# A change to a kernel

A Trainium2 kernel in raw Bass for eight cores. Each change is traced through the code before it is run; then its result is given, and at the end why.

## The inputs

From the reference program:

~~~python
kernel_name = 'mk_macaron_d1_jaxref_1024_b41fd2'
def setup_inputs(seed: int = 0):
    np.random.seed(seed)
    _w = jnp.asarray
    def _L0_attn_setup():
        import jax, jax.numpy as jnp
        import numpy as np
        D = 1024
        H = 16
        DH = D // H
        B, N = (4, 1024)
        key = jax.random.key(seed)
        k0, k1, k2 = jax.random.split(key, 3)
        x = jax.random.normal(k0, (B, N, D), jnp.float32)
        Wkqv = jax.random.normal(k1, (H, D, 2 * D + DH), jnp.float32) * 0.02
        bkqv = jnp.zeros((H, 2 * D + DH), jnp.float32)
        Wp = jax.random.normal(k2, (D, D), jnp.float32) * 0.02
        bp = jnp.zeros((D,), jnp.float32)
        return {'x': x, 'Wkqv': Wkqv, 'bkqv': bkqv, 'Wp': Wp, 'bp': bp}
    _L0_attn_in = _L0_attn_setup()
    def _L0_ffn_setup():
        import jax, jax.numpy as jnp
        import numpy as np
        DM = 1024
        NEXPERTS = 32
        EXPERTSETS = 4
        EXPERTSIZE = 32
        BATCH, SEQ = (4, 2048)
        key = jax.random.key(seed)
        k0, k1, k2, k3 = jax.random.split(key, 4)
        scale = 0.02
        x = jax.random.normal(k0, (BATCH, SEQ, DM), jnp.float32)
        controller = jax.random.normal(k1, (DM, NEXPERTS, EXPERTSETS), jnp.float32) * scale
        f1 = jax.random.normal(k2, (DM, NEXPERTS, EXPERTSETS, EXPERTSIZE), jnp.float32) * scale
        bias = jnp.zeros((NEXPERTS, EXPERTSETS, EXPERTSIZE), jnp.float32)
        f2 = jax.random.normal(k3, (NEXPERTS, EXPERTSETS, EXPERTSIZE, DM), jnp.float32) * scale
        return {'x': x, 'controller': controller, 'f1': f1, 'bias': bias, 'f2': f2}
    _L0_ffn_in = _L0_ffn_setup()
    _d = {
        "L0_attn_x": _L0_attn_in["x"],
        "L0_attn_Wkqv": _L0_attn_in["Wkqv"],
        "L0_attn_bkqv": _L0_attn_in["bkqv"],
        "L0_attn_Wp": _L0_attn_in["Wp"],
        "L0_attn_bp": _L0_attn_in["bp"],
        "L0_ffn_controller": _L0_ffn_in["controller"],
        "L0_ffn_f1": _L0_ffn_in["f1"],
        "L0_ffn_bias": _L0_ffn_in["bias"],
        "L0_ffn_f2": _L0_ffn_in["f2"],
    }
    _x0 = _d["L0_attn_x"]
    _d["L0_attn_x"] = jax.random.normal(jax.random.fold_in(jax.random.key(seed), 1), (8, 2048, 1024), dtype=_x0.dtype)
    del _x0
    return _d
~~~

## The kernel

This version passes the check below. Parts that the changes do not touch are left out, as marked.

~~~python
import contextlib
import numpy as np
import ml_dtypes
import concourse.bass as bass
import concourse.mybir as mybir
from concourse.bass_utils import run_bass_kernel_spmd
F32 = mybir.dt.float32
BF16 = mybir.dt.bfloat16
AF = mybir.ActivationFunctionType
ALU = mybir.AluOpType
AX = mybir.AxisListType.X
N_CORE = 8
T = 2048
D = 1024
H = 16
# ... lines 16 to 22 stand in the diff
    return {0: 32 * ti, 1: 128 + 8 * ti, 2: 160 + 24 * ti}[ph] + k
def _host_consts():
# ... lines 25 to 35 left out
def build_program():
    nc = bass.Bass("TRN2", target_bir_lowering=False,
# ... lines 38 to 44 stand in the diff
    f1 = nc.dram_tensor("f1", [D, NESF], F32, kind="ExternalInput").ap()
    fbias_dc = nc.dram_tensor("fbias_c", [128, 32], F32, kind="ExternalInput").ap()
    f2 = nc.dram_tensor("f2", [NESF, D], F32, kind="ExternalInput").ap()
# ... lines 48 to 56 left out
    stk = contextlib.ExitStack()
    with stk:
        def sem(name):
            return stk.enter_context(nc.semaphore(name))
        s_const = sem("s_const")
        s_ctl = sem("s_ctl")
        s_f1 = sem("s_f1")
        s_fb = sem("s_fb")
# ... lines 65 to 83 stand in the diff
        v_hl = sem("v_hl")
        v_t = sem("v_t")
# ... lines 86 to 94 stand in the diff
        a_ap = sem("a_ap")
        a_ap2 = sem("a_ap2")
        a_rl = sem("a_rl")
# ... lines 98 to 121 stand in the diff
                lnfm=sb(st, "lf" + tag, [128, 4096], BF16),
                updf=sb(st, "up" + tag, [128, 4096], BF16),
                f2sl=[sb(st, f"f2{tag}{i}", [128, 2048], BF16) for i in range(3)],
# ... lines 125 to 133 left out
        ln2_fm = sb(rstk, "ln2_fm", [128, 16384], BF16, side="right")
        p1 = contextlib.ExitStack()
        bufa = ffn_bufs(p1, "a")
# ... lines 137 to 149 stand in the diff
        x1t = sb(p3, "x1t", [128, 4096], F32)
        updf3 = sb(p3, "updf3", [128, 4096], BF16)
        p3.close()
# ... lines 153 to 160 left out
        def ffn_sync(e, ph, b, src, dst):
            if ph == 2:
                e.wait_ge(p_t, tgroup(2, 0, 0))
                e.wait_ge(v_t, tgroup(2, 0, 0))
                e.wait_ge(a_pr, 8 * NT)
                e.wait_ge(s_st, 16 * 2 * NT)
# ... lines 167 to 170 left out
            for ti in range(NT):
                if ti > 0:
                    e.wait_ge(s_st, 16 * (tile_no(ph, ti)))
                    if ph == 0:
                        e.wait_ge(a_ap2, ti)
                e.dma_start(b["xt"][:].rearrange("p (s d) -> p s d", s=4),
                            x4(src)[ti]).then_inc(s_x, 16)
                e.wait_ge(v_t, tgroup(ph, ti, 24))
                e.dma_start(x4(dst)[ti], b["xt"][:].rearrange(
                    "p (s d) -> p s d", s=4)).then_inc(s_st, 16)
# ... lines 181 to 211 stand in the diff
                            x4(xs1)[ti]).then_inc(s_x, 16)
                e.wait_ge(v_t, tgroup(1, ti, 8))
                e.dma_start(x4(xs2)[ti], x1t[:].rearrange(
                    "p (s d) -> p s d", s=4)).then_inc(s_st, 16)
            ffn_sync(e, 2, bufb, xs2, out)
            e.wait_ge(s_st, 16 * 3 * NT)
        def ffn_pool(e, ph, b):
            if ph == 2:
                e.wait_ge(p_t, tgroup(2, 0, 0))
                e.wait_ge(v_t, tgroup(2, 0, 0))
                e.wait_ge(s_st, 16 * 2 * NT)
# ... lines 223 to 236 left out
        def pool_program(e):
            ffn_pool(e, 0, bufa)
            e.wait_ge(p_t, tgroup(0, NT, 0))
# ... lines 240 to 256 stand in the diff
        def transpose4(e, g, src):
            if g >= 2:
                e.wait_ge(v_t, g - 1)
            for q in range(4):
                i = e.transpose(psT[:, 1024 * (g % 2) + 128 * q:
                                    1024 * (g % 2) + 128 * (q + 1)],
                                src(q), ident[:])
# ... lines 264 to 270 stand in the diff
                for c in range(8):
                    transpose4(e, tgroup(ph, ti, 2 * c), lambda q: b["updf"][
# ... lines 273 to 279 left out
                    e.wait_ge(v_t, tgroup(ph, ti, 2 * c + 2))
# ... lines 281 to 321 left out
                if ph == 0:
                    e.wait_ge(a_ap2, ti + 1)
# ... lines 324 to 383 stand in the diff
                    if n >= 4:
                        e.wait_ge(a_pr, n - 3)
# ... lines 386 to 405 left out
        def vstep(i):
            i.then_inc(v_own, 1)
            own["v"] += 1
            return own["v"]
        def ln_dve(e, ph, b, ti, second):
# ... lines 411 to 430 left out
            e.tensor_scalar_add(stat[:, 12:16], stat[:, 12:16], 1e-5).then_inc(v_var, 1)
            e.wait_ge(a_inv, n + 1)
            e.scalar_tensor_tensor(stat[:, 24:28], stat[:, 8:12], -1.0, stat[:, 20:24],
                                   ALU.mult, ALU.mult).then_inc(v_nmi, 1)
        def ffn_dve(e, ph, b):
            for ti in range(NT):
                f = fidx(ph, ti)
                if ti > 0 and ph == 0:
                    e.wait_ge(a_ap2, ti)
# ... lines 440 to 442 left out
                if f > 0:
                    e.wait_ge(p_t, tgroup(ph, ti, 0))
                for s in range(4):
# ... lines 446 to 455 stand in the diff
                    e.wait_ge(p_t, g + 1)
                    e.tensor_copy(b["lnfm"][:, 512 * c: 512 * (c + 1)],
                                  psT[:, 1024 * (g % 2): 1024 * (g % 2) + 512]).then_inc(v_t, 1)
                    g += 1
                    e.wait_ge(p_t, g + 1)
                    e.wait_ge(v_t, g)
                    if 8 * f + c > 0:
                        e.wait_ge(p_lg, 8 * f + c)
                    e.tensor_tensor(b["ln32c"][:], b["lnfm"][:, 512 * c: 512 * (c + 1)],
                                    psT[:, 1024 * (g % 2): 1024 * (g % 2) + 512],
                                    ALU.add).then_inc(v_t, 1)
                e.wait_ge(p_lg, 8 * (f + 1))
# ... lines 468 to 480 stand in the diff
                    e.tensor_tensor(b["mh"][:, 512 * j: 512 * (j + 1)],
                                    b["hs"][:, 512 * (j % 2): 512 * (j % 2) + 512],
                                    bank(1 + j % 2), ALU.mult).then_inc(v_mh, 1)
                for s in range(4):
                    for dhh in range(2):
                        g = tgroup(ph, ti, 16 + 2 * s + dhh)
                        xs = b["xt"][:, 1024 * s + 512 * dhh: 1024 * s + 512 * (dhh + 1)]
                        e.wait_ge(p_t, g + 1)
                        e.tensor_tensor(xs, xs, psT[:, 1024 * (g % 2): 1024 * (g % 2) + 512],
                                        ALU.add).then_inc(v_t, 1)
                if ph == 0:
                    ln_dve(e, ph, b, ti, 1)
                    for c in range(8):
                        g = tgroup(ph, ti, 24 + c)
                        e.wait_ge(p_t, g + 1)
                        e.tensor_copy(ln2_fm[:, 2048 * c + 512 * ti: 2048 * c + 512 * ti + 512],
                                      psT[:, 1024 * (g % 2): 1024 * (g % 2) + 512]).then_inc(v_t, 1)
        def attn_dve(e):
# ... lines 499 to 547 stand in the diff
                for s in range(4):
                    for dhh in range(2):
                        g = tgroup(1, ti, 2 * s + dhh)
                        xs = x1t[:, 1024 * s + 512 * dhh: 1024 * s + 512 * (dhh + 1)]
                        e.wait_ge(p_t, g + 1)
# ... lines 553 to 562 stand in the diff
            ffn_dve(e, 2, bufb)
# ... lines 564 to 567 left out
        def ln_act(e, ph, b, ti, second):
# ... lines 569 to 571 left out
            else:
                e.wait_ge(v_t, tgroup(ph, ti, 24))
# ... lines 574 to 580 stand in the diff
                else:
# ... lines 582 to 585 left out
            e.activation(stat[:, 20:24], stat[:, 16:20], AF.Exp, scale=-0.5).then_inc(a_inv, 1)
            e.wait_ge(v_nmi, n + 1)
        def ffn_act(e, ph, b):
            if ph == 2:
                e.wait_ge(v_t, tgroup(2, 0, 0))
            for ti in range(NT):
# ... lines 592 to 596 left out
                for s in range(4):
# ... lines 598 to 604 stand in the diff
                if ti == 0:
                    e.wait_ge(s_fb, 16 * (1 if ph == 0 else 2))
                for j in range(32):
# ... lines 608 to 611 left out
                    e.activation(b["hs"][:, 512 * (j % 2): 512 * (j % 2) + 512],
                                 bank(3 + j % 2), AF.Relu,
                                 bias=b["fb"][:, j: j + 1]).then_inc(a_rl, 1)
# ... lines 615 to 621 left out
                if ph == 0:
                    ln_act(e, ph, b, ti, 1)
                    for s in range(4):
                        i = e.activation(b["updf"][:, 1024 * s: 1024 * (s + 1)],
                                         b["xt"][:, 1024 * s: 1024 * (s + 1)], AF.Identity,
                                         bias=stat[:, 24 + s: 25 + s],
                                         scale=stat[:, 20 + s: 21 + s])
# ... lines 629 to 666 stand in the diff
                    e.wait_ge(p_o, 8 * ti + db + 1)
                    if ti > 0 and db == 0:
                        e.wait_ge(p_t, tgroup(1, ti, 0))
# ... lines 670 to 676 stand in the diff
            ffn_act(e, 2, bufb)
        blk = stk.enter_context(nc.Block())
# ... lines 679 to 684 left out
def kernel(L0_attn_x, L0_attn_Wkqv, L0_attn_bkqv, L0_attn_Wp, L0_attn_bp,
           L0_ffn_controller, L0_ffn_f1, L0_ffn_bias, L0_ffn_f2):
    x = np.ascontiguousarray(np.asarray(L0_attn_x, dtype=np.float32))
    wkqv_a = np.ascontiguousarray(np.asarray(L0_attn_Wkqv, dtype=np.float32))
    bkqv = np.asarray(L0_attn_bkqv, dtype=np.float32)
    wp_a = np.ascontiguousarray(np.asarray(L0_attn_Wp, dtype=np.float32))
    bp = np.asarray(L0_attn_bp, dtype=np.float32)
    ctrl_a = np.ascontiguousarray(
        np.asarray(L0_ffn_controller, dtype=np.float32).reshape(D, 128))
    f1_a = np.ascontiguousarray(
        np.asarray(L0_ffn_f1, dtype=np.float32).reshape(D, NESF))
# ... lines 696 to 712 stand in the diff
    in_maps = [dict(shared, x=np.ascontiguousarray(x[i])) for i in range(N_CORE)]
    res = run_bass_kernel_spmd(nc, in_maps, core_ids=list(range(N_CORE)))
    return np.stack([np.asarray(r["out"], dtype=np.float32) for r in res.results])
~~~

## The check

Each version is built for the chip and then run in the instruction-level simulator with its race detector on. The run must end, and the outputs must be finite and agree with the reference within bounds. A version can fail by a data race, a semaphore race, a deadlock, NaN or inf, wrong values, a read of memory that it has not written, or a refusal by the build. The simulator fills memory that was never written with NaN and refuses most reads of bytes that still belong to an earlier tile. The race detector takes semaphore waits and drains, with what follows from them, as order. Queue order serves between TensorE's matmuls and transposes, except in the row-tile case below; on another engine it does not order a compute instruction's write after an earlier compute instruction's read, whatever the distance. It also counts as data races, when nothing orders them, two engines on one PSUM bank and 32-partition quadrant, reads included; two matmuls from different row tiles of one tiling mode into one bank and quadrant; and two Pool instructions in which different Q7 cores both read or both write the same 16 partitions, the cores being counted from each operand's start partition. A wait on an engine's compute instruction covers its earlier compute instructions. Most reads of SBUF or PSUM bytes last written under another tensor's name are refused, padding included.

## Change 1, to the kernel above

~~~diff
--- before.py
+++ after.py
@@ -16,7 +16,39 @@
 NT = 4
 NESF = 4096
 OF = 2112
-GROUPS = [(0, 512), (512, 512), (1024, 512), (1536, 512), (2048, 64)]
+NSTEP = 16 * H
+ORDER = [3, 15, 0, 14, 1, 13, 2, 12, 4, 11, 5, 10, 6, 9, 7, 8]
+def runs(first, n, longest):
+    out = []
+    for i in range(n):
+        if out and (first + i) % 6 and out[-1][1] < longest:
+            out[-1][1] += 1
+        else:
+            out.append([i, 1])
+    return out
+def banks_of(qb):
+    return (qb + 4) // 4
+def ring_starts():
+    n, pieces = 0, 0
+    m0, q0, v0, s0, sc, ex = [], [], [], [], [], [0]
+    scores = 0
+    for h in range(H):
+        m0.append(n)
+        n += 16
+        q0.append(n)
+        n += 32
+        v0.append(n)
+        n += 16 if h % 2 == 0 else 0
+        for p in range(16):
+            nb = banks_of(ORDER[p])
+            s0.append(n)
+            sc.append(scores)
+            scores += nb
+            pieces += len(runs(n, nb, 2))
+            ex.append(pieces)
+            n += nb
+    return m0, q0, v0, s0, sc, ex
+RM, RQ, RV, RS, SCORES, PIECES = ring_starts()
 def ln_index(ph, ti, second):
     return 2 * ti + second if ph == 0 else 8 + ti
 def tgroup(ph, ti, k):
@@ -38,7 +70,13 @@
                    detect_race_conditions=False)
     x_in = nc.dram_tensor("x", [T, D], F32, kind="ExternalInput").ap()
     wkqv = nc.dram_tensor("wkqv", [H, D, OF], F32, kind="ExternalInput").ap()
-    bkqv_c = nc.dram_tensor("bkqv_c", [128, H * 17], F32, kind="ExternalInput").ap()
+    wqT = nc.dram_tensor("wqT", [H, D, D], F32, kind="ExternalInput").ap()
+    wkT = nc.dram_tensor("wkT", [H, D, D], F32, kind="ExternalInput").ap()
+    wv = nc.dram_tensor("wv", [D, D], F32, kind="ExternalInput").ap()
+    bkqv = nc.dram_tensor("bkqv", [H, OF], F32, kind="ExternalInput").ap()
+    bv_r = nc.dram_tensor("bv_r", [1, D], F32, kind="ExternalInput").ap()
+    bqT = nc.dram_tensor("bqT", [128, 8 * H], F32, kind="ExternalInput").ap()
+    bkT = nc.dram_tensor("bkT", [128, 8 * H], F32, kind="ExternalInput").ap()
     wp = nc.dram_tensor("wp", [D, D], F32, kind="ExternalInput").ap()
     bp_c = nc.dram_tensor("bp_c", [128, 8], F32, kind="ExternalInput").ap()
     ctrl = nc.dram_tensor("ctrl", [D, 128], F32, kind="ExternalInput").ap()
@@ -65,19 +103,26 @@
         s_x = sem("s_x")
         s_f2 = [sem(f"s_f2{i}") for i in range(3)]
         s_st = sem("s_st")
-        s_w = [sem(f"s_w{i}") for i in range(5)]
-        s_vt = sem("s_vt")
-        s_pt = sem("s_pt")
+        s_wqk = sem("s_wqk")
+        s_nat = [sem(f"s_nat{i}") for i in range(4)]
+        s_bq = sem("s_bq")
+        s_bk = sem("s_bk")
+        s_wv = sem("s_wv")
+        s_row = sem("s_row")
+        s_pt = [sem(f"s_pt{i}") for i in range(4)]
+        s_sa = sem("s_sa")
         s_wp = sem("s_wp")
         p_t = sem("p_t")
         p_lg = sem("p_lg")
         p_h = sem("p_h")
         p_f2 = sem("p_f2")
-        p_pj = sem("p_pj")
-        p_sc = sem("p_sc")
+        p_m = sem("p_m")
+        p_q = sem("p_q")
+        p_v = sem("p_v")
+        p_s = sem("p_s")
         p_av = sem("p_av")
+        p_c = sem("p_c")
         p_o = sem("p_o")
-        v_init = sem("v_init")
         v_own = sem("v_own")
         v_var = sem("v_var")
         v_nmi = sem("v_nmi")
@@ -86,9 +131,13 @@
         v_lg = sem("v_lg")
         v_perm = sem("v_perm")
         v_mh = sem("v_mh")
-        v_kv = sem("v_kv")
-        v_mx = sem("v_mx")
-        v_nrm = sem("v_nrm")
+        v_c = sem("v_c")
+        v_m = sem("v_m")
+        v_nat = sem("v_nat")
+        v_wc = sem("v_wc")
+        v_v = sem("v_v")
+        v_nm = sem("v_nm")
+        v_o = sem("v_o")
         a_own = sem("a_own")
         a_sq = sem("a_sq")
         a_inv = sem("a_inv")
@@ -98,24 +147,23 @@
         a_ev = sem("a_ev")
         a_q = sem("a_q")
         a_ex = sem("a_ex")
-        a_o = sem("a_o")
         a_pr = sem("a_pr")
         def sb(st, name, shape, dt, **k):
             return st.enter_context(nc.sbuf_tensor(name, shape, dt, **k))
         ident = sb(stk, "ident", [128, 128], BF16)
         mneg = sb(stk, "mneg", [128, 128], F32)
-        bkqv_sb = sb(stk, "bkqv_sb", [128, H * 17], F32)
-        bkqvq_sb = sb(stk, "bkqvq_sb", [128, H * 17], F32)
         bp_sb = sb(stk, "bp_sb", [128, 8], F32)
-        sqscr = sb(stk, "sqscr", [128, 2048], F32)
         stat = sb(stk, "stat", [128, 32], F32)
-        smx = sb(stk, "smx", [128, 16], F32)
         psF = stk.enter_context(nc.psum_tensor("psF", [128, 3072], F32))
-        psT = stk.enter_context(nc.psum_tensor("psT", [128, 2048], BF16))
+        pst = contextlib.ExitStack()
+        psT = pst.enter_context(nc.psum_tensor("psT", [128, 2048], BF16))
+        pst.close()
+        psO = stk.enter_context(nc.psum_tensor("psO", [128, 1024], F32))
         def bank(b, w=512, off=0):
             return psF[:, 512 * b + off: 512 * b + off + w]
         def ffn_bufs(st, tag):
             return dict(
+                sq=sb(st, "sq" + tag, [128, 2048], F32),
                 f1=sb(st, "f1" + tag, [128, 32768], BF16),
                 mh=sb(st, "mh" + tag, [128, 16384], BF16),
                 xt=sb(st, "xt" + tag, [128, 4096], F32),
@@ -137,13 +185,30 @@
         p1.close()
         sa = sb(rstk, "sa", [128, 16384], BF16, side="right")
         p2 = contextlib.ExitStack()
-        Qb = sb(p2, "Qb", [128, 16384], BF16)
-        Kb = sb(p2, "Kb", [128, 16384], BF16)
-        Vfm = sb(p2, "Vfm", [128, 2048], BF16)
-        Vtm = sb(p2, "Vtm", [128, 2048], BF16)
-        Pst = [sb(p2, f"Pst{i}", [128, 2048], BF16) for i in range(2)]
-        PTs = sb(p2, "PTs", [128, 2048], BF16)
-        wsl = [sb(p2, f"wsl{i}", [128, 4096], BF16) for i in range(5)]
+        wq_sb = sb(p2, "wq_sb", [128, 8192], BF16)
+        wk_sb = sb(p2, "wk_sb", [128, 8192], BF16)
+        M_sb = sb(p2, "M_sb", [128, 8192], BF16)
+        Q_sb = sb(p2, "Q_sb", [128, 16384], BF16)
+        V_sb = sb(p2, "V_sb", [128, 2048], BF16)
+        wv_sb = sb(p2, "wv_sb", [128, 8 * 130], BF16)
+        stg = sb(p2, "stg", [128, 2048], BF16)
+        P_sb = [sb(p2, f"P_sb{i}", [128, 2048 if i % 2 else 1024], BF16) for i in range(4)]
+        PT_sb = [sb(p2, f"PT_sb{i}", [128, 2048 if i % 2 else 1024], BF16) for i in range(4)]
+        nat = [sb(p2, f"nat{i}", [128, 1024], BF16) for i in range(4)]
+        bq_row = sb(p2, "bq_row", [128, 1024], F32)
+        bk_row = sb(p2, "bk_row", [128, 1024], F32)
+        bv_row = sb(p2, "bv_row", [128, 1024], F32)
+        bqT_sb = sb(p2, "bqT_sb", [128, 8 * H], F32)
+        bkT_sb = sb(p2, "bkT_sb", [128, 8 * H], F32)
+        ones = sb(p2, "ones", [128, 128], F32)
+        c_sb = sb(p2, "c_sb", [128, H], F32)
+        u_sb = sb(p2, "u_sb", [128, 16], F32)
+        w_sb = sb(p2, "w_sb", [128, 16], F32)
+        t_sb = sb(p2, "t_sb", [128, 32], F32)
+        mxv = sb(p2, "mxv", [128, 16], F32)
+        nmx = sb(p2, "nmx", [128, 8], F32)
+        smx = sb(p2, "smx", [128, 16], F32)
+        lsum = sb(p2, "lsum", [128, 8], F32)
         p2.close()
         p3 = contextlib.ExitStack()
         wp_sb = sb(p3, "wp_sb", [128, 8192], BF16)
@@ -181,31 +246,31 @@
         def sync_program(e):
             e.dma_start(ident[:], c_ident).then_inc(s_const, 16)
             e.dma_start(mneg[:], c_mneg).then_inc(s_const, 16)
-            e.dma_start(bkqv_sb[:], bkqv_c).then_inc(s_const, 16)
             e.dma_start(bp_sb[:], bp_c).then_inc(s_const, 16)
             ffn_sync(e, 0, bufa, x_in, xs1)
-            for h in range(H):
-                e.wait_ge(v_kv, 36 * (h + 1))
-                if h > 0:
-                    e.wait_ge(p_av, 16 * h)
-                    e.wait_ge(s_pt, 16 * 16 * h)
+            e.wait_ge(p_t, tgroup(0, NT, 0))
+            e.wait_ge(v_t, tgroup(0, NT, 0))
+            e.wait_ge(a_ap2, NT)
+            e.wait_ge(s_st, 16 * NT)
+            e.dma_start(bv_row[:], bv_r[0, :].partition_broadcast(128)).then_inc(s_row, 16)
+            e.dma_start(bqT_sb[:], bqT).then_inc(s_row, 16)
+            e.dma_start(bkT_sb[:], bkT).then_inc(s_row, 16)
+            for k in range(NSTEP):
+                n = ORDER[k % 16] + 1
+                e.wait_ge(a_ex, PIECES[k + 1])
+                if k >= 4:
+                    e.wait_ge(p_av, k - 3)
                 e.dma_start_transpose(
-                    Vtm[:].rearrange("p (i q) -> p i q", i=16),
-                    Vfm[:].rearrange("p (i k) -> p i k", i=16)).then_inc(s_vt, 16)
-                for qb in range(16):
-                    n = qb + 1
-                    k = 16 * h + qb
-                    e.wait_ge(v_nrm, k + 1)
-                    if k > 0:
-                        e.wait_ge(p_av, k)
-                        e.wait_ge(s_pt, 16 * k)
-                    e.wait_ge(s_vt, 16 * (h + 1))
+                    PT_sb[k % 4][:, 0: 128 * n].rearrange("p (i q) -> p i q", i=n),
+                    P_sb[k % 4][:, 0: 128 * n].rearrange("p (i k) -> p i k", i=n)
+                ).then_inc(s_pt[k % 4], 16)
+                if k % 32 == 31:
+                    hp = k // 32
+                    e.wait_ge(v_o, k + 1)
                     e.dma_start_transpose(
-                        PTs[:, 0: 128 * n].rearrange("p (i q) -> p i q", i=n),
-                        Pst[qb % 2][:, 0: 128 * n].rearrange(
-                            "p (i k) -> p i k", i=n)).then_inc(s_pt, 16)
-            e.wait_ge(p_av, 16 * H)
-            e.wait_ge(a_o, 16 * H)
+                        sa[:, 2048 * hp: 2048 * (hp + 1)].rearrange("p (i q) -> p i q", i=16),
+                        stg[:].rearrange("p (i k) -> p i k", i=16)).then_inc(s_sa, 16)
+            e.wait_ge(s_sa, 16 * 8)
             for ti in range(NT):
                 e.wait_ge(s_st, 16 * tile_no(1, ti))
                 e.dma_start(x1t[:].rearrange("p (s d) -> p s d", s=4),
@@ -240,17 +305,54 @@
             e.wait_ge(v_t, tgroup(0, NT, 0))
             e.wait_ge(a_ap2, NT)
             e.wait_ge(s_st, 16 * NT)
+            nn = 0
+            def natural(col, h):
+                nonlocal nn
+                for c in range(8):
+                    if nn >= 4:
+                        e.wait_ge(v_nat, nn - 3)
+                    e.dma_start(nat[nn % 4][:], wkqv[h, 128 * c: 128 * (c + 1),
+                                                     col: col + 1024]).then_inc(s_nat[nn % 4], 16)
+                    nn += 1
+            def head_weights(h):
+                if h > 0:
+                    e.wait_ge(p_m, 16 * h)
+                e.dma_start(wq_sb[:].rearrange("p (c i) -> p c i", c=8),
+                            wqT[h].rearrange("(c p) i -> p c i", p=128)).then_inc(s_wqk, 16)
+                e.dma_start(wk_sb[:].rearrange("p (c i) -> p c i", c=8),
+                            wkT[h].rearrange("(c p) i -> p c i", p=128)).then_inc(s_wqk, 16)
+            def value_weights(g):
+                if g > 0:
+                    e.wait_ge(p_v, 16 * g)
+                e.dma_start(wv_sb[:].rearrange("p (c n) -> p c n", c=8)[:, :, 0:128],
+                            wv.rearrange("(c p) n -> p c n", p=128)[
+                                :, :, 128 * g: 128 * (g + 1)]).then_inc(s_wv, 16)
+            def key_row(h):
+                if h > 0:
+                    e.wait_ge(v_nat, nn)
+                e.dma_start(bk_row[:], bkqv[h, 0:1024].partition_broadcast(128)
+                            ).then_inc(s_bk, 16)
+            head_weights(0)
+            e.dma_start(bq_row[:], bkqv[0, 1024:2048].partition_broadcast(128)).then_inc(s_bq, 16)
+            natural(0, 0)
+            for h in range(2):
+                key_row(h)
+                natural(1024, h)
+            value_weights(0)
             for h in range(H):
-                for g in range(5):
-                    g0, gw = GROUPS[g]
-                    if h > 0:
-                        e.wait_ge(p_pj, 68 * (h - 1) + (16 * (g + 1) if g < 4 else 68))
-                        e.wait_ge(s_w[g], 16 * h)
-                    e.dma_start(wsl[g][:, 0:8 * gw].rearrange("p (c e) -> p c e", c=8),
-                                wkqv[h].rearrange("(c p) e -> p c e", p=128)[
-                                    :, :, g0:g0 + gw]).then_inc(s_w[g], 16)
-            e.wait_ge(p_av, 16 * H)
-            e.wait_ge(a_o, 16 * H)
+                if h + 1 < H:
+                    e.wait_ge(v_nat, nn)
+                    e.dma_start(bq_row[:], bkqv[h + 1, 1024:2048].partition_broadcast(128)
+                                ).then_inc(s_bq, 16)
+                    natural(0, h + 1)
+                if h + 2 < H:
+                    key_row(h + 2)
+                    natural(1024, h + 2)
+                if h % 2 == 1 and h + 1 < H:
+                    value_weights((h + 1) // 2)
+                if h + 1 < H:
+                    head_weights(h + 1)
+            e.wait_ge(s_sa, 16 * 8)
             e.dma_start(wp_sb[:].rearrange("p (c d) -> p c d", c=8),
                         wp.rearrange("(c p) d -> p c d", p=128)).then_inc(s_wp, 16)
             ffn_pool(e, 2, bufb)
@@ -264,7 +366,7 @@
             i.then_inc(p_t, 1)
         def ffn_pe(e, ph, b):
             f = fidx(ph, 0)
-            e.wait_ge(s_const, 64)
+            e.wait_ge(s_const, 48)
             for ti in range(NT):
                 f = fidx(ph, ti)
                 e.wait_ge(v_hl, 4 * (f + 1))
@@ -324,60 +426,103 @@
                     for c in range(8):
                         transpose4(e, tgroup(ph, ti, 24 + c), lambda q: b["updf"][
                             :, 1024 * q + 128 * c: 1024 * q + 128 * (c + 1)])
-        SET = [[0, 1, 2, 3], [3, 4, 5, 0]]
+        def ring_release(n):
+            h = max(i for i in range(H) if RM[i] <= n)
+            if n < RQ[h]:
+                return v_m, 16 * h + n - RM[h] + 1
+            if n < RV[h]:
+                return a_q, 32 * h + n - RQ[h] + 1
+            if n < RS[16 * h]:
+                return v_v, 16 * (h // 2) + n - RV[h] + 1
+            k = max(i for i in range(16 * h, 16 * h + 16) if RS[i] <= n)
+            r = runs(RS[k], banks_of(ORDER[k % 16]), 2)
+            piece = max(i for i in range(len(r)) if r[i][0] <= n - RS[k])
+            return a_ex, PIECES[k] + piece + 1
         def attn_pe(e):
+            def take(n):
+                if n >= 6:
+                    e.wait_ge(*ring_release(n - 6))
+                return n % 6
+            def values(k):
+                n = ORDER[k % 16] + 1
+                c0 = 64 * ((k // 16) % 2)
+                e.wait_ge(s_pt[k % 4], 16 * (k // 4 + 1))
+                if k >= 2:
+                    e.wait_ge(v_o, k - 1)
+                for i2 in range(n):
+                    i = e.matmul(psO[:, 512 * (k % 2): 512 * (k % 2) + 64],
+                                 PT_sb[k % 4][:, 128 * i2: 128 * (i2 + 1)],
+                                 V_sb[:, 128 * i2 + c0: 128 * i2 + c0 + 64],
+                                 start=(i2 == 0), stop=(i2 == n - 1))
+                i.then_inc(p_av, 1)
             e.wait_ge(v_t, tgroup(0, NT, 0))
             e.wait_ge(a_ev, 2 * NT)
+            e.wait_ge(v_c, 1)
+            for c in range(8):
+                i = e.matmul(psO[:, 0:H], ones[:], bqT_sb[:, H * c: H * (c + 1)],
+                             start=(c == 0), stop=(c == 7))
+            i.then_inc(p_c, 1)
+            e.wait_ge(v_c, 2)
             for h in range(H):
-                for j in range(17):
-                    g, jj = min(j // 4, 4), j % 4
-                    gw = GROUPS[g][1]
-                    m = 128 if j < 16 else 64
-                    for ts in range(4):
-                        if ts == 0 and jj == 0:
-                            e.wait_ge(s_w[g], 16 * (h + 1))
-                        if j == 0 and h > 0:
-                            e.wait_ge(a_o, 16 * h)
-                        elif 0 < j <= 8:
-                            e.wait_ge(v_kv, 36 * h + 4 * (j - 1) + ts + 1)
-                        elif j > 8:
-                            e.wait_ge(a_q, 32 * h + 4 * (j - 9) + ts + 1)
+                e.wait_ge(s_wqk, 32 * (h + 1))
+                for ib in range(8):
+                    for jh in range(2):
+                        b = take(RM[h] + 2 * ib + jh)
                         for c in range(8):
-                            i = e.matmul(
-                                psF[0:m, 512 * ts: 512 * ts + 512],
-                                wsl[g][:, gw * c + 128 * jj: gw * c + 128 * jj + m],
-                                ln2_fm[:, 2048 * c + 512 * ts: 2048 * c + 512 * (ts + 1)],
-                                start=(c == 0), stop=(c == 7))
-                        i.then_inc(p_pj, 1)
-                e.wait_ge(v_kv, 36 * (h + 1))
-                e.wait_ge(a_q, 32 * (h + 1))
-                for qb in range(16):
-                    k = 16 * h + qb
-                    st = SET[qb % 2]
-                    W = 128 * (qb + 1)
-                    nb = (W + 511) // 512
-                    if k > 1:
-                        e.wait_ge(a_o, k - 1)
-                    for c in range(8):
-                        for i2 in range(nb):
-                            kw = min(512, W - 512 * i2)
-                            i = e.matmul(
-                                bank(st[i2], kw),
-                                Qb[:, 2048 * c + 128 * qb: 2048 * c + 128 * (qb + 1)],
-                                Kb[:, 2048 * c + 512 * i2: 2048 * c + 512 * i2 + kw],
-                                start=(c == 0), stop=(c == 7))
-                    i.then_inc(p_sc, 1)
-                    e.wait_ge(s_pt, 16 * (k + 1))
-                    for i2 in range(qb + 1):
-                        i = e.matmul(
-                            psF[0:64, 512 * st[1]: 512 * st[1] + 128],
-                            Vtm[:, 128 * i2: 128 * i2 + 64],
-                            PTs[:, 128 * i2: 128 * (i2 + 1)],
-                            start=(i2 == 0), stop=(i2 == qb))
-                    i.then_inc(p_av, 1)
+                            i = e.matmul(bank(b),
+                                         wq_sb[:, 1024 * c + 128 * ib: 1024 * c + 128 * (ib + 1)],
+                                         wk_sb[:, 1024 * c + 512 * jh: 1024 * c + 512 * (jh + 1)],
+                                         start=(c == 0), stop=(c == 7))
+                        i.then_inc(p_m, 1)
+                    if h > 0 and 1 <= ib <= 3:
+                        values(16 * h - 4 + ib)
+                for ts in range(4):
+                    for jb in range(8):
+                        if ts == 0:
+                            e.wait_ge(v_m, 16 * h + (15 if jb < 4 else 16))
+                        b = take(RQ[h] + 8 * ts + jb)
+                        for c in range(8):
+                            i = e.matmul(bank(b),
+                                         M_sb[:, 1024 * c + 128 * jb: 1024 * c + 128 * (jb + 1)],
+                                         ln2_fm[:, 2048 * c + 512 * ts: 2048 * c + 512 * (ts + 1)],
+                                         start=(c == 0), stop=(c == 7))
+                        i.then_inc(p_q, 1)
+                if h % 2 == 0:
+                    e.wait_ge(v_wc, h // 2 + 1)
+                    e.wait_ge(s_wv, 16 * (h // 2 + 1))
+                    for tb in range(16):
+                        b = take(RV[h] + tb)
+                        for c in range(8):
+                            i = e.matmul(bank(b, 130),
+                                         ln2_fm[:, 2048 * c + 128 * tb: 2048 * c + 128 * (tb + 1)],
+                                         wv_sb[:, 130 * c: 130 * (c + 1)],
+                                         start=(c == 0), stop=(c == 7))
+                        i.then_inc(p_v, 1)
+                for p in range(16):
+                    k = 16 * h + p
+                    qb = ORDER[p]
+                    if p == 0:
+                        e.wait_ge(a_q, 32 * h + 8)
+                    elif p == 1:
+                        e.wait_ge(a_q, 32 * (h + 1))
+                    for i2 in range(banks_of(qb)):
+                        kw = min(512, 128 * (qb + 1) - 512 * i2)
+                        b = take(RS[k] + i2)
+                        for c in range(8):
+                            i = e.matmul(bank(b, kw),
+                                         Q_sb[:, 2048 * c + 128 * qb: 2048 * c + 128 * (qb + 1)],
+                                         ln2_fm[:, 2048 * c + 512 * i2: 2048 * c + 512 * i2 + kw],
+                                         start=(c == 0), stop=(c == 7))
+                        i.then_inc(p_s, 1)
+                    if p >= 3:
+                        if p == 3 and h % 2 == 0:
+                            e.wait_ge(v_v, 16 * (h // 2 + 1))
+                        values(k - 3)
+            for k in range(NSTEP - 3, NSTEP):
+                values(k)
         def proj_pe(e):
             e.wait_ge(s_wp, 16)
-            e.wait_ge(a_o, 16 * H)
+            e.wait_ge(s_sa, 16 * 8)
             for ti in range(NT):
                 for db in range(8):
                     n = 8 * ti + db
@@ -446,10 +591,10 @@
                     half = (s % 2) * 1024
                     up = b["updf"][:, 1024 * s: 1024 * (s + 1)]
                     e.wait_ge(a_ap, 4 * f + s + 1)
-                    w = vstep(e.tensor_copy(up, sqscr[:, half: half + 1024]))
+                    w = vstep(e.tensor_copy(up, b["sq"][:, half: half + 1024]))
                     e.wait_ge(v_own, w)
                     e.tensor_tensor(b["mh"][:, 1024 * s: 1024 * (s + 1)],
-                                    sqscr[:, half: half + 1024], up,
+                                    b["sq"][:, half: half + 1024], up,
                                     ALU.subtract).then_inc(v_hl, 1)
                 for c in range(8):
                     g = tgroup(ph, ti, 2 * c)
@@ -468,13 +613,13 @@
                 e.wait_ge(s_ctl, 48 * (1 if ph == 0 else 2))
                 w = vstep(e.tensor_tensor(b["lg"][:], bank(0), b["tie"][:], ALU.add))
                 e.wait_ge(v_own, w)
-                w = vstep(e.reduce_max(sqscr[:, 0:16].rearrange("p (g o) -> p g o", o=1),
+                w = vstep(e.reduce_max(b["sq"][:, 0:16].rearrange("p (g o) -> p g o", o=1),
                                        b["lg"][:].rearrange("p (g t) -> p g t", g=16), AX))
                 e.wait_ge(v_own, w)
                 for g in range(16):
                     i = e.tensor_single_scalar(b["perm"][:, 32 * g: 32 * (g + 1)],
                                                b["lg"][:, 32 * g: 32 * (g + 1)],
-                                               sqscr[:, g: g + 1], ALU.is_equal)
+                                               b["sq"][:, g: g + 1], ALU.is_equal)
                 i.then_inc(v_perm, 1)
                 for j in range(32):
                     e.wait_ge(a_rl, 32 * f + j + 1)
@@ -499,49 +644,104 @@
             e.wait_ge(p_t, tgroup(0, NT, 0))
             e.wait_ge(a_ap2, NT)
             e.wait_ge(s_st, 16 * NT)
-            zero = vstep(e.memset(Vfm[64:128, :], 0.0))
-            e.wait_ge(v_own, zero)
+            w = vstep(e.memset(ones[:], 1.0))
+            e.wait_ge(s_row, 48)
+            e.wait_ge(v_own, w)
+            e.scalar_tensor_tensor(bqT_sb[:], bqT_sb[:], 1.0 / 32.0, bkT_sb[:],
+                                   ALU.mult, ALU.mult).then_inc(v_c, 1)
+            nn = 0
+            def natural(row, to):
+                nonlocal nn
+                for c in range(8):
+                    e.wait_ge(s_nat[nn % 4], 16 * (nn // 4 + 1))
+                    e.scalar_tensor_tensor(nat[nn % 4][:], nat[nn % 4][:], 1.0 / 32.0, row[:],
+                                           ALU.mult, ALU.mult,
+                                           accum_out=to[:, c: c + 1]).then_inc(v_nat, 1)
+                    nn += 1
+            def query_bias(h):
+                e.wait_ge(s_bq, 16 * (h + 1))
+                natural(bq_row, u_sb[:, 8 * (h % 2): 8 * (h % 2) + 8])
+            def key_bias(h):
+                e.wait_ge(s_bk, 16 * (h + 1))
+                natural(bk_row, w_sb[:, 8 * (h % 2): 8 * (h % 2) + 8])
+            def output(k):
+                qb, h = ORDER[k % 16], k // 16
+                np_ = PIECES[k + 1] - PIECES[k]
+                if k % 32 == 0 and k > 0:
+                    e.wait_ge(s_sa, 16 * (k // 32))
+                e.wait_ge(a_ex, PIECES[k + 1])
+                w = vstep(e.reduce_sum(lsum[:, k % 4: k % 4 + 1],
+                                       smx[:, 4 * (k % 4): 4 * (k % 4) + np_], AX))
+                e.wait_ge(v_own, w)
+                w = vstep(e.reciprocal(lsum[:, 4 + k % 4: 5 + k % 4], lsum[:, k % 4: k % 4 + 1]))
+                e.wait_ge(p_av, k + 1)
+                e.wait_ge(v_own, w)
+                e.tensor_scalar_mul(stg[:, 128 * qb + 64 * (h % 2): 128 * qb + 64 * (h % 2) + 64],
+                                    psO[:, 512 * (k % 2): 512 * (k % 2) + 64],
+                                    lsum[:, 4 + k % 4: 5 + k % 4]).then_inc(v_o, 1)
+            e.wait_ge(p_c, 1)
+            e.tensor_copy(c_sb[:], psO[:, 0:H]).then_inc(v_c, 1)
+            query_bias(0)
+            key_bias(0)
+            key_bias(1)
             for h in range(H):
-                for j in range(8):
-                    for ts in range(4):
-                        e.wait_ge(p_pj, 68 * h + 4 * j + ts + 1)
-                        e.tensor_scalar_add(
-                            Kb[:, 2048 * j + 512 * ts: 2048 * j + 512 * (ts + 1)], bank(ts),
-                            bkqv_sb[:, 17 * h + j: 17 * h + j + 1]).then_inc(v_kv, 1)
-                if h > 0:
-                    e.wait_ge(s_vt, 16 * h)
-                for ts in range(4):
-                    e.wait_ge(p_pj, 68 * h + 64 + ts + 1)
-                    e.tensor_scalar_add(
-                        Vfm[0:64, 512 * ts: 512 * (ts + 1)],
-                        psF[0:64, 512 * ts: 512 * ts + 512],
-                        bkqv_sb[0:64, 17 * h + 16: 17 * h + 17]).then_inc(v_kv, 1)
-                for qb in range(16):
-                    k = 16 * h + qb
-                    par = qb % 2
-                    st = SET[par]
-                    W = 128 * (qb + 1)
-                    nb = (W + 511) // 512
-                    db, off = st[nb - 1], W - 512 * (nb - 1) - 128
-                    e.wait_ge(p_sc, k + 1)
-                    w = vstep(e.tensor_tensor(bank(db, 128, off), bank(db, 128, off),
+                for ib in range(8):
+                    for jh in range(2):
+                        n = 2 * ib + jh
+                        e.wait_ge(p_m, 16 * h + n + 1)
+                        e.tensor_copy(M_sb[:, 1024 * ib + 512 * jh: 1024 * ib + 512 * (jh + 1)],
+                                      bank((RM[h] + n) % 6)).then_inc(v_m, 1)
+                    if h > 0 and 1 <= ib <= 3:
+                        output(16 * h - 4 + ib)
+                if h % 2 == 0:
+                    e.wait_ge(v_nat, nn)
+                    e.tensor_copy(wv_sb[:].rearrange("p (c n) -> p n c", c=8)[:, 128:130, :],
+                                  w_sb[:].rearrange("p (n c) -> p n c", n=2)).then_inc(v_wc, 1)
+                if h + 1 < H:
+                    query_bias(h + 1)
+                if h + 2 < H:
+                    e.wait_ge(v_wc, h // 2 + 1)
+                    key_bias(h + 2)
+                if h % 2 == 0:
+                    for tb in range(16):
+                        b = (RV[h] + tb) % 6
+                        e.wait_ge(p_v, 16 * (h // 2) + tb + 1)
+                        e.tensor_tensor(t_sb[:, 2 * tb: 2 * tb + 2], bank(b, 2, 128),
+                                        c_sb[:, h: h + 2], ALU.add)
+                        e.tensor_tensor(V_sb[:, 128 * tb: 128 * (tb + 1)], bank(b, 128),
+                                        bv_row[:, 64 * h: 64 * h + 128], ALU.add).then_inc(v_v, 1)
+                    e.wait_ge(v_v, 16 * (h // 2 + 1))
+                for p in range(16):
+                    k = 16 * h + p
+                    qb = ORDER[p]
+                    nb = banks_of(qb)
+                    kw = 128 * (qb + 1) - 512 * (nb - 1)
+                    m0 = 8 * (k % 2)
+                    nv = 0
+                    if nb > 1:
+                        e.wait_ge(p_s, SCORES[k] + nb - 1)
+                    for i0, n in runs(RS[k], nb - 1, 8):
+                        b = (RS[k] + i0) % 6
+                        vstep(e.reduce_max(mxv[:, m0 + nv: m0 + nv + 1], bank(b, 512 * n), AX))
+                        nv += 1
+                    b = (RS[k] + nb - 1) % 6
+                    e.wait_ge(p_s, SCORES[k] + nb)
+                    w = vstep(e.tensor_tensor(bank(b, 128, kw - 128), bank(b, 128, kw - 128),
                                               mneg[:], ALU.add))
                     e.wait_ge(v_own, w)
-                    for i2 in range(nb):
-                        w = vstep(e.reduce_max(stat[:, 20 + i2: 21 + i2],
-                                               bank(st[i2], min(512, W - 512 * i2)), AX))
+                    w = vstep(e.reduce_max(mxv[:, m0 + nv: m0 + nv + 1], bank(b, kw), AX))
+                    nv += 1
                     e.wait_ge(v_own, w)
-                    e.reduce_max(stat[:, 26 + par: 27 + par], stat[:, 20: 20 + nb], AX,
-                                 negate=True).then_inc(v_mx, 1)
-                    e.wait_ge(a_ex, k + 1)
-                    w = vstep(e.reduce_sum(smx[:, 8 + 2 * par: 9 + 2 * par],
-                                           smx[:, 4 * par: 4 * par + nb], AX))
+                    w = vstep(e.reduce_max(nmx[:, k % 4: k % 4 + 1], mxv[:, m0: m0 + nv], AX,
+                                           negate=True))
+                    t = t_sb[:, 2 * qb + h % 2: 2 * qb + h % 2 + 1]
                     e.wait_ge(v_own, w)
-                    w = vstep(e.reciprocal(smx[:, 12 + 2 * par: 14 + 2 * par],
-                                           smx[:, 8 + 2 * par: 10 + 2 * par]))
-                    e.wait_ge(v_own, w)
-                    e.tensor_scalar_mul(Pst[par][:, 0:W], Pst[par][:, 0:W],
-                                        smx[:, 12 + 2 * par: 13 + 2 * par]).then_inc(v_nrm, 1)
+                    e.scalar_tensor_tensor(nmx[:, 4 + k % 4: 5 + k % 4], nmx[:, k % 4: k % 4 + 1],
+                                           t, t, ALU.subtract, ALU.add).then_inc(v_nm, 1)
+                    if p >= 3:
+                        output(k - 3)
+            for k in range(NSTEP - 3, NSTEP):
+                output(k)
         def proj_dve(e):
             for ti in range(NT):
                 e.wait_ge(s_x, 16 * (tile_no(1, ti) + 1))
@@ -553,10 +753,7 @@
                         e.tensor_tensor(xs, xs, psT[:, 1024 * (g % 2): 1024 * (g % 2) + 512],
                                         ALU.add).then_inc(v_t, 1)
         def dve_program(e):
-            e.wait_ge(s_const, 64)
-            e.tensor_scalar_mul(bkqvq_sb[:], bkqv_sb[:], 1.0 / 32.0).then_inc(v_init, 1)
-            e.memset(smx[:], 1.0).then_inc(v_init, 1)
-            e.wait_ge(v_init, 2)
+            e.wait_ge(s_const, 48)
             ffn_dve(e, 0, bufa)
             attn_dve(e)
             proj_dve(e)
@@ -574,7 +771,7 @@
             if n > 0:
                 e.wait_ge(v_nmi, n)
             for s in range(4):
-                i = e.activation(sqscr[:, 0:1024], b["xt"][:, 1024 * s: 1024 * (s + 1)],
+                i = e.activation(b["sq"][:, 0:1024], b["xt"][:, 1024 * s: 1024 * (s + 1)],
                                  AF.Square, accum_out=stat[:, 4 + s:5 + s])
                 if s < 3:
                     e.wait_ge(a_own, astep(i))
@@ -598,7 +795,7 @@
                     if 4 * f + s >= 2:
                         e.wait_ge(v_hl, 4 * f + s - 1)
                     half = (s % 2) * 1024
-                    e.activation(sqscr[:, half: half + 1024],
+                    e.activation(b["sq"][:, half: half + 1024],
                                  b["xt"][:, 1024 * s: 1024 * (s + 1)], AF.Identity,
                                  bias=stat[:, 24 + s: 25 + s],
                                  scale=stat[:, 20 + s: 21 + s]).then_inc(a_ap, 1)
@@ -629,38 +826,32 @@
                     i.then_inc(a_ap2, 1)
         def attn_act(e):
             e.wait_ge(v_t, tgroup(0, NT, 0))
-            e.wait_ge(v_init, 2)
             for h in range(H):
-                for j in range(8):
-                    for ts in range(4):
-                        e.wait_ge(p_pj, 68 * h + 32 + 4 * j + ts + 1)
-                        e.activation(
-                            Qb[:, 2048 * j + 512 * ts: 2048 * j + 512 * (ts + 1)],
-                            bank(ts), AF.Identity,
-                            bias=bkqvq_sb[:, 17 * h + 8 + j: 17 * h + 9 + j],
-                            scale=1.0 / 32.0).then_inc(a_q, 1)
-                for qb in range(16):
-                    k = 16 * h + qb
-                    par = qb % 2
-                    st = SET[par]
+                e.wait_ge(v_nat, 8 if h == 0 else 16 * h + 16)
+                for n in range(32):
+                    ts, jb = n // 8, n % 8
+                    e.wait_ge(p_q, 32 * h + n + 1)
+                    e.activation(
+                        Q_sb[:, 2048 * jb + 512 * ts: 2048 * jb + 512 * (ts + 1)],
+                        bank((RQ[h] + n) % 6), AF.Identity,
+                        bias=u_sb[:, 8 * (h % 2) + jb: 8 * (h % 2) + jb + 1],
+                        scale=1.0 / 32.0).then_inc(a_q, 1)
+                for p in range(16):
+                    k = 16 * h + p
+                    qb = ORDER[p]
                     W = 128 * (qb + 1)
-                    nb = (W + 511) // 512
-                    e.wait_ge(v_mx, k + 1)
-                    if k >= 2:
-                        e.wait_ge(s_pt, 16 * (k - 1))
-                    for i2 in range(nb):
-                        kw = min(512, W - 512 * i2)
-                        i = e.activation(Pst[par][:, 512 * i2: 512 * i2 + kw],
-                                         bank(st[i2], kw), AF.Exp,
-                                         bias=stat[:, 26 + par: 27 + par],
-                                         accum_out=smx[:, 4 * par + i2: 4 * par + i2 + 1])
-                    i.then_inc(a_ex, 1)
-                    e.wait_ge(p_av, k + 1)
-                    ro = 64 * (h % 2)
-                    e.activation(
-                        sa[ro:ro + 64, 2048 * (h // 2) + 128 * qb:
-                           2048 * (h // 2) + 128 * (qb + 1)],
-                        psF[0:64, 512 * st[1]: 512 * st[1] + 128], AF.Copy).then_inc(a_o, 1)
+                    nb = banks_of(qb)
+                    e.wait_ge(v_nm, k + 1)
+                    if k >= 4:
+                        e.wait_ge(s_pt[k % 4], 16 * (k // 4))
+                    for x, (i0, n) in enumerate(runs(RS[k], nb, 2)):
+                        c0 = 512 * i0
+                        c1 = min(W, 512 * (i0 + n))
+                        e.activation(P_sb[k % 4][:, c0: c1],
+                                     bank((RS[k] + i0) % 6, c1 - c0), AF.Exp,
+                                     bias=nmx[:, 4 + k % 4: 5 + k % 4],
+                                     accum_out=smx[:, 4 * (k % 4) + x: 4 * (k % 4) + x + 1]
+                                     ).then_inc(a_ex, 1)
         def proj_act(e):
             for ti in range(NT):
                 for db in range(8):
@@ -670,7 +861,7 @@
                     e.activation(updf3[:, 512 * db: 512 * (db + 1)], bank(db % 4),
                                  AF.Identity, bias=bp_sb[:, db: db + 1]).then_inc(a_pr, 1)
         def act_program(e):
-            e.wait_ge(s_const, 64)
+            e.wait_ge(s_const, 48)
             ffn_act(e, 0, bufa)
             attn_act(e)
             proj_act(e)
@@ -696,17 +887,22 @@
     fb = np.asarray(L0_ffn_bias, dtype=np.float32).reshape(NESF)
     f2_a = np.ascontiguousarray(
         np.asarray(L0_ffn_f2, dtype=np.float32).reshape(NESF, D))
-    bkqv_c = np.zeros((128, H * 17), dtype=np.float32)
-    for h in range(H):
-        for j in range(16):
-            bkqv_c[:, 17 * h + j] = bkqv[h, 128 * j: 128 * (j + 1)]
-        bkqv_c[0:64, 17 * h + 16] = bkqv[h, 2048:2112]
+    wqT = np.ascontiguousarray(wkqv_a[:, :, D:2 * D].transpose(0, 2, 1))
+    wkT = np.ascontiguousarray(wkqv_a[:, :, 0:D].transpose(0, 2, 1))
+    wv = np.ascontiguousarray(wkqv_a[:, :, 2 * D:].transpose(1, 0, 2)).reshape(D, D)
+    bkqv = np.ascontiguousarray(bkqv)
+    bv_r = np.ascontiguousarray(bkqv[:, 2 * D:]).reshape(1, D)
+    bqT = np.ascontiguousarray(
+        bkqv[:, D:2 * D].reshape(H, 8, 128).transpose(2, 1, 0)).reshape(128, 8 * H)
+    bkT = np.ascontiguousarray(
+        bkqv[:, 0:D].reshape(H, 8, 128).transpose(2, 1, 0)).reshape(128, 8 * H)
     bp_c = np.ascontiguousarray(bp.reshape(8, 128).T)
     fbias_c = np.ascontiguousarray(fb.reshape(32, 128).T)
     ident, mneg, tie_tile, E = _host_consts()
     nc = build_program()
     shared = {
-        "wkqv": wkqv_a, "bkqv_c": bkqv_c, "wp": wp_a, "bp_c": bp_c,
+        "wkqv": wkqv_a, "wqT": wqT, "wkT": wkT, "wv": wv, "bkqv": bkqv,
+        "bv_r": bv_r, "bqT": bqT, "bkT": bkT, "wp": wp_a, "bp_c": bp_c,
         "ctrl": ctrl_a, "f1": f1_a, "fbias_c": fbias_c, "f2": f2_a,
         "c_ident": ident, "c_mneg": mneg, "c_tie": tie_tile, "c_E": E,
     }
~~~

### Trace

1. Hunks in order.
- Constants: `GROUPS` gives way to `ORDER`, `runs`, `banks_of` and ring tables over the six banks of psF.
- DRAM inputs: transposed Wq and Wk, Wv, bias rows.
- Semaphores replaced; `v_init`, `a_o`, `p_pj` gone.
- `sqscr` becomes `b["sq"]`, first in each FFN buffer set; psT is closed and psO (two banks) is allocated after it.
- p2 buffers replaced.
- sync: three constants instead of four, per-step transposes of P, eight transposes of `stg` into `sa`.
- Pool: natural rows, head weights, value weights.
- PE: M, Q, V, scores, values. DVE: bias sums, M copy, V, max, output. ACT: Q evacuation and Exp.
- Waits of 64 on s_const become 48; the host arrays follow.

2. Algebra. wq_sb holds [e, i] and wk_sb [e, j], so the first product is M = Wq Wk^T. `M_sb` as lhsT gives Q[j, t], and scores are Q against `ln2_fm`. The old code took K from output columns 0:1024 and Q from 1024:2048; `wkT` and `wqT` agree. u = Wk·bq/32 is the Q bias. The remaining bias terms are constant along a softmax row. `nmx` is (−max − t) + t, still −max up to rounding. Normalising after P·V is equivalent.

3. Space in p2, bytes per partition: wq, wk, M 49152; Q 32768; V 4096; wv 2080; stg 4096; P and PT 24576; nat 8192; three rows 12288; bqT, bkT, ones 1536; small ones 512. Sum 139296. With ln2_fm and sa (65536) and 928 of constants it is 205760, against about 212992 usable in the Trainium skill's SBUF size table. It fits by about 7 KiB. PSUM: 6 + 2 banks. Does sq enlarge the FFN phase? It replaces an 8192-byte global buffer, so no.

4. P sizes. Odd p has qb 15..8 and 2048 columns; even p has qb 3,0,1,2,4..7, at most 8·128 = 1024. k%4 has the parity of p, so nothing runs out of bounds.

5. Ring, head 0: M takes n = 0..15, Q 16..47, V 48..63, scores from 64. n=6 waits v_m 1, n=22 waits a_q 1. Score p=0 (qb 3) is slot 64, bank 4; p=1 (qb 15) is 65..68, banks 5,0,1,2, Exp runs [5], [0,1], [2]: three pieces inside the four `smx` columns. `ring_release` returns the right piece, so a bank is reused only after Exp. Could DVE share a bank with ACT? Exp waits v_nm k+1, which follows all DVE work on those banks. DVE's early maxima touch nb−1 banks while PE writes only the last.

6. psO over psT. Does PE write while DVE reads psT? `e.wait_ge(v_t, tgroup(0, NT, 0))` precedes it. Columns 0:H are written with start before `tensor_copy(c_sb...)`, and v_c 2 precedes the next use. `values(k)` waits v_o k−1, so output(k−2) has left that bank. proj starts after s_sa 128, which follows v_o 256; psT is then written by transposes before it is read.

7. Natural rows. Pool order is Wk(0), Wq(0), Wq(1), then Wk(h+1), Wq(h+2); DVE order is query_bias(0), key_bias(0), key_bias(1), then the same pairs. Slot reuse waits v_nat nn−3, the release of nn−4. ACT's wait is 8, then 32 for h=1 (24 initial + 8), 48 for h=2, and 256 for h=15: 24 + 14·16 + 8 = 256. bq_row and bk_row reloads wait for all earlier v_nat. w_sb slots are rewritten after v_wc. u_sb parity slots: DVE at head h has waited on p_m, whose ring waits follow head h−1's Exps and so ACT's Q reads.

8. wv_sb columns 0:128 come from the DMA, 128:130 from `tensor_copy(wv_sb...)`; PE waits both s_wv and v_wc, so all 130 columns are written. value_weights(1) waits p_v 16. The head 2 copy follows p_m of head 2, after PE's earlier V reads.

9. Same-engine reuse on DVE, which queue order does not cover. nmx and smx slot k+4: output(k) waited a_ex for k before nm(k+4), and ACT's v_nm wait covers the DVE reads. `lsum[4+k%4]` at k+4: output(k+4) waits a_ex, hence v_nm k+5, issued after output(k). mxv at k+2 follows the v_own wait of k. t_sb at the next even head follows p_v, whose ring waits lead through a_ex to v_nm. c_sb's read is ordered through PE's v_c 2 and p_m. All close through transitive waits.

10. M_sb: jb < 4 needs M column halves jh=0 up to ib=7, the 15th copy: `15 if jb < 4 else 16`. Overwrite by head h+1 waits p_m, after head h's Q matmuls on PE. Q_sb overwrite waits p_q of h+1, after h's scores. Score p=0 uses tokens 384..511, the first eight Q evacuations; p=1 waits for all. V_sb's overwrite waits p_v, after `values(16h−1)` at ib=3.

11. Transposes: sync waits PIECES[k+1] and p_av k−3 before writing PT slot k%4. ACT waits s_pt before rewriting P. All crossbar transposes are on one stream, so the skill's two-stream corruption does not arise. stg: sync waits v_o 32·(hp+1), and DVE waits s_sa at k=32, 64, ... .

12. Deadlock? At head 1, output(13) follows M copies ib=0,1 and waits p_av 14; PE issues values(13) after M ib=1. Its v_o 12 is output(11), done at p=14. M ib=1 needs Exp(15), which needs transpose(11), which needs values(7): done. At k=31 sync waits v_o 32; values(31) is at ib=3 of head 2 and needs transpose(31), already issued, and v_o 30, from output(29) at ib=1. Pool's wait for v_nat in iteration h is served after M of h, and head_weights(h+1) waits p_m only. No cycle; the last three values and outputs drain after the loops.

13. Phase boundaries. s_const has exactly three DMAs, 48. In phase 2 sq lies over wp_sb; ACT waits v_t tgroup(2,0,0), after PE's last projection. x1t lies at 16384..32768, under f1, whose load waits s_st. In attn_dve the `ones` memset has no v_t wait, but p_t covers all but the last DVE copies, and those write ln2_fm. Mixed-dtype `scalar_tensor_tensor` with `accum_out` into F32 is the least certain operand for the builder; the Trainium skill describes a Vector accumulator output, and the pages on that engine state no bar to it.

14. No fault was found. The riskiest new access is psO over psT and its two-bank alternation, closed by `e.wait_ge(v_t, tgroup(0, NT, 0))` and `e.wait_ge(v_o, k - 1)`. The remaining doubt is in builder details and tight DVE reuse. The forecast is a pass.

Verdict before the run: it passes the check (chance of passing: 77 in 100).

### Result

The version passed the check. It also gave the right result on a Trainium2 chip.

## Why change 1 passed

A near version failed with a data race:

~~~text
RaceCondition: Single-core race (core 0)
WRITE(junk) without proper synchronization with prior op WRITE(junk) which is DVE instruction #444, but this WRITE is only synchronized with DVE instructions through #442.
Prior Instruction I-26038 : DVE TensorScalarPtr out=[dt.bfloat16@junk_set:[[1024, 128], [1, 1024]], dt.float32@u_sb_set:[[16, 128], [1, 1]]] in=[dt.bfloat16@nat0_set:[[1024, 128], [1, 1024]], 0.03125, dt.float32@bq_row_set:[[1024, 128], [1, 1024]]] op0=AluOpType.mult reverse0=False op1=AluOpType.mult reverse1=False apply_transpose=False is_tensor_scalar_addr=False is_scalar_tensor_tensor=True is_tensor_tensor_scan=False negate_second_output=False  update:S[v_nat]++1
[cut]
~~~

From that version to this one:

~~~diff
--- before.py
+++ after.py
@@ -196,5 +196,4 @@
         PT_sb = [sb(p2, f"PT_sb{i}", [128, 2048 if i % 2 else 1024], BF16) for i in range(4)]
         nat = [sb(p2, f"nat{i}", [128, 1024], BF16) for i in range(4)]
-        junk = sb(p2, "junk", [128, 1024], BF16)
         bq_row = sb(p2, "bq_row", [128, 1024], F32)
         bk_row = sb(p2, "bk_row", [128, 1024], F32)
@@ -656,5 +655,5 @@
                 for c in range(8):
                     e.wait_ge(s_nat[nn % 4], 16 * (nn // 4 + 1))
-                    e.scalar_tensor_tensor(junk[:], nat[nn % 4][:], 1.0 / 32.0, row[:],
+                    e.scalar_tensor_tensor(nat[nn % 4][:], nat[nn % 4][:], 1.0 / 32.0, row[:],
                                            ALU.mult, ALU.mult,
                                            accum_out=to[:, c: c + 1]).then_inc(v_nat, 1)
@@ -671,4 +670,5 @@
                 if k % 32 == 0 and k > 0:
                     e.wait_ge(s_sa, 16 * (k // 32))
+                e.wait_ge(a_ex, PIECES[k + 1])
                 w = vstep(e.reduce_sum(lsum[:, k % 4: k % 4 + 1],
                                        smx[:, 4 * (k % 4): 4 * (k % 4) + np_], AX))
~~~

The easiest place to break is the bias sum, whose full product nobody reads but which must be written somewhere. The near version sent all of them to one `junk`. Its run reports `WRITE(junk)` against DVE instruction #444, ordered only through #442. The printed prior instruction writes `junk` and `u_sb` from `nat0` and `bq_row`, so the pair is likely the first two of `query_bias(0)`. Their waits are on different `s_nat` semaphores and show only that DMAs landed.

Here the product goes back into `nat[nn % 4]`. Four neighbours write four tensors. A slot returns only after Pool's `e.wait_ge(v_nat, nn - 3)`, which counts the write of nn−4, then the DMA, then DVE's `e.wait_ge(s_nat[nn % 4], 16 * (nn // 4 + 1))`. The deciding rule is the task's check, borne out by the message: DVE queue order alone does not order these writes.

The other differing line, `e.wait_ge(a_ex, PIECES[k + 1])` before `reduce_sum` of `smx`, orders that read after every Exp piece. Without it the only wait naming step k, `e.wait_ge(p_av, k + 1)`, came after the sum. For most steps PE's ring waits on `a_ex`, passed on through `p_s` or `p_m`, already order the sum. The last three outputs, after the loop, have no such later wait, so a race there is likely; it was not run.

The trace in hindsight. The forecast was right. Step 7 decided it: its slot chain, "Slot reuse waits v_nat nn−3, the release of nn−4", is what orders the in-place writes, though the step treats it as reuse by the DMA and does not name the write-after-write hazard. Step 9 cites the a_ex wait for slot k+4, not for the sum's own read of `smx`. Recounted: 139296 and 205760 bytes, pieces [5], [0,1], [2], and 256 at h=15. The pass settles step 13's doubt over the mixed-dtype operand with `accum_out`, and, for the simulator, the tight DVE reuse of step 9; the right result on a chip was reported separately.

To carry over. When a Vector instruction is kept only for its accumulator output, check where its discarded full-size result lands: repeated writes to one scratch need a wait or an explicit drain between them, or slots whose reuse already passes through the engine's own semaphore.
